# A change to a kernel

A Trainium2 kernel in raw Bass. Each change is traced through the code before it is run; then its result is given, and at the end why.

## The inputs

From the reference program:

~~~python
kernel_name = 'mk_adaln_d1_jaxref_r4_f8030c'
_drawn_inputs = setup_inputs
def setup_inputs(seed: int=0):
    np.random.seed(seed)
    _w = jnp.asarray
    def _L0_attn_setup():
        import jax, jax.numpy as jnp
        import numpy as np
        BATCH, SEQ, D_MODEL, D_STATE = (4, 1024, 512, 256)
        key = jax.random.key(seed)
        kx, kb, kc = jax.random.split(key, 3)
        x = jax.random.normal(kx, (BATCH, SEQ, D_MODEL), dtype=jnp.float32)
        B = jax.random.normal(kb, (D_STATE, D_MODEL), dtype=jnp.float32) * 0.01
        C = jax.random.normal(kc, (D_MODEL, D_STATE), dtype=jnp.float32) * 0.01
        D = jnp.zeros((D_MODEL,), dtype=jnp.float32)
        return {'x': x, 'B': B, 'C': C, 'D': D}
    _L0_attn_in = _L0_attn_setup()
    def _L0_ffn_setup():
        import jax, jax.numpy as jnp
        import numpy as np
        E = 8
        K = 2
        DIM = 512
        INTER = 352
        N_SHARED = 2
        STD = 0.02
        key = jax.random.key(seed)
        ks = jax.random.split(key, 9)
        B, S = (2, 512)
        return {'x': jax.random.normal(ks[0], (B, S, DIM), dtype=jnp.float32), 'gate_w': jax.random.normal(ks[1], (E, DIM), dtype=jnp.float32) * STD, 'router_bias': jnp.zeros((E,), dtype=jnp.float32), 'W1': jax.random.normal(ks[2], (E, DIM, INTER), dtype=jnp.float32) * STD, 'W3': jax.random.normal(ks[3], (E, DIM, INTER), dtype=jnp.float32) * STD, 'W2': jax.random.normal(ks[4], (E, INTER, DIM), dtype=jnp.float32) * STD, 'sw1': jax.random.normal(ks[5], (N_SHARED * INTER, DIM), dtype=jnp.float32) * STD, 'sw3': jax.random.normal(ks[6], (N_SHARED * INTER, DIM), dtype=jnp.float32) * STD, 'sw2': jax.random.normal(ks[7], (DIM, N_SHARED * INTER), dtype=jnp.float32) * STD}
    _L0_ffn_in = _L0_ffn_setup()
    _L0_c = _w((lambda *s: np.random.randn(*s).astype(np.float32) * 0.05)(1, 512))
    _L0_wmod = _w((lambda *s: np.random.randn(*s).astype(np.float32) * 0.05)(512, 6 * 512) * 512 ** (-0.5))
    _d = {'L0_attn_x': _L0_attn_in['x'], 'L0_attn_B': _L0_attn_in['B'], 'L0_attn_C': _L0_attn_in['C'], 'L0_attn_D': _L0_attn_in['D'], 'L0_ffn_gate_w': _L0_ffn_in['gate_w'], 'L0_ffn_router_bias': _L0_ffn_in['router_bias'], 'L0_ffn_W1': _L0_ffn_in['W1'], 'L0_ffn_W3': _L0_ffn_in['W3'], 'L0_ffn_W2': _L0_ffn_in['W2'], 'L0_ffn_sw1': _L0_ffn_in['sw1'], 'L0_ffn_sw3': _L0_ffn_in['sw3'], 'L0_ffn_sw2': _L0_ffn_in['sw2'], 'L0_c': _L0_c, 'L0_wmod': _L0_wmod}
    _x0 = _d['L0_attn_x']
    _d['L0_attn_x'] = jax.random.normal(jax.random.fold_in(jax.random.key(seed), 1), (1, 2048, 512), dtype=_x0.dtype)
    del _x0
    return _d
def setup_inputs(seed=0):
    import zlib
    import numpy as np
    out = dict(_drawn_inputs(seed))
    spreads = {'L0_attn_D': (0.0, 0.325), 'L0_ffn_router_bias': (0.0, 0.8)}
    factors = {'L0_attn_B': 6.532,
     'L0_attn_C': 6.521,
     'L0_ffn_gate_w': 8.0,
     'L0_ffn_W1': 7.96,
     'L0_ffn_W3': 7.806,
     'L0_ffn_W2': 7.794,
     'L0_ffn_sw1': 3.999,
     'L0_ffn_sw3': 3.911,
     'L0_ffn_sw2': 3.904}
    for name, (base, spread) in spreads.items():
        noise = np.random.default_rng([zlib.crc32(name.encode()), seed]).standard_normal(out[name].shape)
        drawn = base * np.exp(spread * noise) if base else spread * noise
        out[name] = jnp.asarray(drawn.astype(out[name].dtype))
    for name, factor in factors.items():
        out[name] = (out[name] * factor).astype(out[name].dtype)
    return out
~~~

## The kernel

This version passes the check below. Parts that the changes do not touch are left out, as marked.

~~~python
from contextlib import ExitStack
import concourse.bass as bass
from concourse import mybir
F32 = mybir.dt.float32
F32R = mybir.dt.float32r
BF16 = mybir.dt.bfloat16
I32 = mybir.dt.int32
U32 = mybir.dt.uint32
ALU = mybir.AluOpType
ACT = mybir.ActivationFunctionType
AX = mybir.AxisListType
P = 128
T, D, N, F, E = 2048, 512, 256, 352, 8
KD, KN = D // P, N // P
NT = T // P
NP = NT // 2
KF = -(-F // P)
FP = KF * P
UP = 2 * F
WSZ = KD * UP + KF * D
WDN = KD * UP
SMAX = 2 * T // P + E
SMIN = 2 * T // P
R = T + P
KR = 20
SHARED_A, SHARED_B = E + 1, E
EPS = 1e-5
BIG = 3.0e38
# ... lines 29 to 35 left out
CW = _at
TB_ROW, TB_OFF, TB_NEED = 0, SMAX, 2 * SMAX
TB_ORDER = 3 * SMAX
TB_FIN = TB_ORDER + E + 2
TB_N = TB_FIN + E + 2
TB_ITERS = TB_N + E
TB_JEND, TB_COFF, TB_CNEED = TB_ITERS + 1, TB_ITERS + 2, TB_ITERS + 3
TB_PAR = TB_ITERS + 4
TBW = TB_PAR + E + 4
def build(nc, x, ccol, wmod, bt, ct, dvec, gwt, rb, w_all, consts, out):
    hs = nc.dram_tensor("hs_rows", (T, D), F32, kind="Internal").ap()
    xs = nc.dram_tensor("xs_rows", (E * R + P, D), F32, kind="Internal").ap()
    ys = nc.dram_tensor("ys_rows", (SMAX * P, D), F32, kind="Internal").ap()
    with ExitStack() as ctx:
        def sb(name, shape, dt=F32):
            return ctx.enter_context(nc.sbuf_tensor(name, shape, dt))
        def sem(name):
            return ctx.enter_context(nc.semaphore(name))
        bank = [ctx.enter_context(nc.psum_tensor(f"bank{i}", [P, 512], F32)) for i in range(8)]
        cst = sb("cst", [P, CW])
        def const(name):
            return cst[:, COL[name][0]:COL[name][1]]
# ... lines 58 to 64 left out
        mods = sb("mods", [P, 6, D])
# ... lines 66 to 78 left out
        zrow = sb("zrow", [P, D])
        tbuf = sb("tbuf", [P, 2, D])
        tmpa = sb("tmpa", [P, 2, D])
# ... lines 82 to 96 left out
        sc = sb("sc", [P, NT, E])
        oh = [sb("oh1", [P, NT, E]), sb("oh2", [P, NT, E])]
        sel = sb("sel", [P, 2, E])
        ra = sb("ra", [P, 2, E])
        rc = sb("rc", [P, 2, E])
        rm = sb("rm", [P, 2])
# ... lines 103 to 116 stand in the diff
        base = sb("base", [P, E])
        ne = sb("ne", [1, E])
        rmt = sb("rmt", [1, E])
        ordn = sb("ordn", [1, E])
        tq = sb("tq", [1, SMAX + 1])
        tqi = sb("tqi", [1, SMAX + 1], I32)
        xah, xal = sb("xah", [P, 2, D], F32R), sb("xal", [P, 2, D], F32R)
        xbh = thi[:, :, :].rearrange("p a b -> p (a b)").rearrange("p (b d) -> p b d", b=2)
        xbl = tlo[:, :, :].rearrange("p a b -> p (a b)").rearrange("p (b d) -> p b d", b=2)
        s1 = sb("s1", [P, F])
        gbuf = sb("gbuf", [P, FP])
        gth, gtl = sb("gth", [P, FP], F32R), sb("gtl", [P, FP], F32R)
# ... lines 129 to 135 stand in the diff
        dbc = st[:, :, :].rearrange("p k n -> p (k n)")
        silb = [gbuf[:, k * P:(k + 1) * P] for k in range(KF)] + [big3[:, 0:P]]
        ring = [x_all[:, NT // 2 + r * KD:NT // 2 + (r + 1) * KD, :] for r in range(2)] + [
            raw[:, r * KD * D:(r + 1) * KD * D].rearrange("p (k n) -> p k n", k=KD) for r in range(2)]
# ... lines 140 to 146 left out
        s_mod = sem("s_mod")
# ... lines 148 to 151 left out
        s_ga, s_gb = sem("s_ga"), sem("s_gb")
# ... lines 153 to 157 left out
        chain = sem("chain")
# ... lines 159 to 169 left out
        s_xa, s_xb, s_xd = sem("s_xa"), sem("s_xb"), sem("s_xd")
# ... lines 171 to 173 left out
        s_h2 = sem("s_h2")
        s_nat = sem("s_nat")
        s_h2T = sem("s_h2T")
        s_xtf = sem("s_xtf")
# ... lines 178 to 190 stand in the diff
            for n in ("xt", "xhi", "xlo", "up", "silu", "g", "gt", "ghi", "glo", "dn", "y", "idx", "g8"):
                q[sec, n] = sem(f"{n}_{sec}")
            q[sec, "xin"] = [sem(f"xin{j}_{sec}") for j in range(2)]
            q[sec, "ydma"] = [sem(f"ydma{j}_{sec}") for j in range(2)]
# ... lines 195 to 198 left out
        def iterations(eng, body, first=0):
            for it in range(first, 4):
                body(it, it, it)
            with eng.Fori(4, NP) as it:
                body(it, 4, NP - 1)
            for it in range(NP, NP + 4):
                body(it, it, it)
        at = [0]
        def value(eng, v):
            if isinstance(v, int):
                return v
            at[0] += 1
            reg = eng.alloc_register(f"value{at[0]}")
            eng.reg_mov(reg, v)
# ... lines 213 to 220 stand in the diff
            with eng.Fori(1, count - 1) as i:
                for j in range(2):
                    step(i, j, False, False)
            for j in range(2):
                step(count - 1, j, False, j == 1)
        @block.sync
        def _(sp):
            wm_v = wmod.rearrange("(k p) (j n) -> j p k n", p=P, j=6)
            x_v = x.rearrange("(g b p) d -> g p b d", b=4, p=P)
            def piece(i):
                if i >= 4:
                    sp.wait_ge(s_mod, i - 3)
# ... lines 233 to 241 left out
            sp.dma_start(dbc, dvec.to_broadcast([P, D])).then_inc(l_attn, 16)
# ... lines 243 to 248 left out
            sp.dma_start(rbias[:, :], rb.to_broadcast([P, E])).then_inc(l_gate, 16)
            sp.wait_ge(s_mod, 6)
# ... lines 251 to 253 left out
            sp.dma_start(ys[SMIN * P:, :].rearrange("(s p) d -> p s d", p=P),
                         zrow[:, :].unsqueeze(1).to_broadcast([P, SMAX - SMIN, D])).then_inc(s_pad, 16)
            sp.dma_start(xs[E * R:, :], zrow[:, :]).then_inc(s_pad, 16)
            def body(it, lo, hi):
                if live(4, lo, hi):
# ... lines 259 to 268 stand in the diff
                    sp.dma_start(hs[bass.ds(p * 2 * P, 2 * P), :].rearrange("(b p) d -> p b d", p=P),
                                 h2[:, :, :]).then_inc(s_nat, 16)
            sp.wait_ge(s_a12, 3)
            sp.wait_ge(s_colT, 1)
            iterations(sp, body)
# ... lines 274 to 291 stand in the diff
                def part(i, j, first):
                    m = 1 - j
                    row = tile_row(i * 2 + (j + 3), i * (2 * P) + (j + 3) * P)
                    sp.wait_ge(q[sec, "xt"], i * 2 + (j + 2))
                    load(sec, m, row)
                    if not first:
# ... lines 298 to 300 left out
                part(0, 0, True)
                part(0, 1, False)
                with sp.Fori(1, count - 2) as i:
                    for j in range(2):
                        part(i, j, False)
                part(count - 2, 0, False)
                store(count - 2, 0)
                store(count - 2, 1)
                for j in range(2):
                    store(count - 1, j)
            def store_y(i, j):
                sp.wait_ge(q["B", "y"], i * 2 + (j + 1))
                sp.dma_start(ys[bass.ds(i * (2 * P) + j * P, P), :], ybuf[:, j, :]).then_inc(q["B", "ydma"][j], 16)
            stream("B", iters, store_y)
            sp.wait_ge(q["B", "xt"], iters * 2)
            for j in range(2):
                load("C", j, j * P)
            def store_out(i, j):
                sp.wait_ge(s_c4, i * 2 + (j + 1))
                sp.dma_start(out[bass.ds(i * (2 * P) + j * P, P), :], ybuf[:, j, :]).then_inc(q["C", "ydma"][j], 16)
            stream("C", NP, store_out)
            for j in range(2):
                sp.wait_ge(q["C", "ydma"][j], 16 * NP)
        @block.gpsimd
        def _(pool):
            pool.memset(eps_t[:, :], EPS).then_inc(pchain, 1)
            pool.memset(mhalf[:, :], -0.5).then_inc(pchain, 1)
            pool.memset(zrow[:, :], 0.0).then_inc(pchain, 1)
            pool.wait_ge(pchain, 3)
            def fetch(row, off, slot_free):
                pool.dma_start(raw[:, :], w_all[bass.ds(row * P, P), :]).then_inc(w_raw, 16)
                slot_free()
                pool.dma_start(whi[:, bass.ds(off, WSZ)], w_all[bass.ds(row * P, P), :],
                               max_dma_last_dim=8192).then_inc(w_hi, 16)
            def low_part(n, off, part):
                if part == 0:
                    pool.wait_ge(w_raw, n * 16 + 16)
                    pool.wait_ge(w_hi, n * 16 + 16)
                a, w = part * (WSZ // 4), WSZ // 4
                ins = pool.tensor_tensor(wlo[:, off + a:off + a + w], raw[:, a:a + w],
                                         whi[:, off + a:off + a + w].bitcast(F32), ALU.subtract)
                if part == 3:
                    ins.then_inc(w_ready, 1)
            def low(n, off):
                pool.wait_ge(w_raw, n * 16 + 16)
# ... lines 346 to 355 stand in the diff
                    for j in range(2):
                        pool.tensor_tensor(tmpa[:, j, :], tmpa[:, j, :], a12[:, 1, :], ALU.add).then_inc(s_xb, 1)
# ... lines 358 to 363 stand in the diff
                    pool.tensor_tensor(ve2[:, :], mv2[:, :, 1], eps_t[:, :], ALU.add).then_inc(s_ve2, 1)
                    pool.wait_ge(s_ve2, p + 1)
                    if lo > 2:
                        pool.wait_ge(s_h2, p * 2)
                    pool.tensor_tensor(rs2[:, :], ve2[:, :], mhalf[:, :], ALU.pow).then_inc(s_rs2, 1)
                if live(0, lo, hi):
                    pool.wait_ge(s_st1, it * 2 + 2)
                    pool.tensor_tensor(ve1[:, :], mv1[:, :, 1], eps_t[:, :], ALU.add).then_inc(s_ve1, 1)
                    pool.wait_ge(s_ve1, it + 1)
# ... lines 373 to 378 stand in the diff
                        pool.wait_ge(q["A", "y"], p * 2 + (j + 1))
                        xt = x_all[:, bass.ds(p * 2 + j, 1), :].rearrange("p a d -> p (a d)")
                        pool.tensor_tensor(xt, xt, fbuf, ALU.add).then_inc(s_fa, 1)
                if live(4, lo, hi):
# ... lines 383 to 404 stand in the diff
                pool.tensor_tensor(cga[:, n, :], cga[:, n, :], mods[:, 2, :], ALU.mult).then_inc(s_cga, 1)
            pool.tensor_tensor(a12[:, 0, :], dbc, mods[:, 2, :], ALU.mult).then_inc(s_a12, 1)
            pool.wait_ge(s_a12, 1)
            pool.tensor_tensor(a12[:, 1, :], a12[:, 0, :], mods[:, 0, :], ALU.mult).then_inc(s_a12, 1)
# ... lines 409 to 416 stand in the diff
            pool.wait_ge(s_tab, 1)
            for j in range(2):
                pool.wait_ge(q["B", "xin"][j], 16)
            jend = table(TB_JEND, 3, E + 2)
            with pool.Fori(2, jend) as n:
                row = table(n + (TB_ORDER - 1), 0, E)
                fin = table(n + (TB_FIN - 2), 0, SMAX)
                off = table(n + (TB_PAR), 0, WSZ)
                pool.wait_ge(w_ready, n)
                fetch(row, off, lambda: (pool.wait_ge(q["A", "dn"], NT), pool.wait_ge(q["B", "dn"], fin)))
                low(n, off)
            iters = pairs_of_b(pool)
            stored = value(pool, iters * 16)
            pool.wait_ge(s_tab, 1)
            for j in range(2):
                pool.wait_ge(q["B", "ydma"][j], stored)
            def gather(i, j, first):
                known, used = value(pool, i * 4 + (2 * j + 2)), None if first else value(pool, i * 2 + (j - 1))
                pool.wait_ge(s_tab, 1)
                pool.wait_ge(q["C", "idx"], known)
                if not first:
                    pool.wait_ge(s_c2, used)
                for k, dst in ((0, tbuf), (1, xtf)):
                    pool.indirect_dma_start(dst[:, j, :], None, ys[:, :],
                                            bass.IndirectOffsetOnAxis(ap=idx[j][k][:, :], axis=0)
# ... lines 442 to 444 left out
            with pool.Fori(1, NP) as i:
# ... lines 446 to 448 left out
        def _(act):
            def hidden(p, j, lo):
# ... lines 451 to 454 left out
                act.activation(s1[:, :], bank[2][:, 0:F], ACT.Silu).then_inc(q["A", "silu"], 1)
# ... lines 456 to 458 left out
                act.activation(gth[:, :], bank[4 + j][:, 0:FP], ACT.Copy).then_inc(q["A", "ghi"], 1)
            def body(it, lo, hi):
                if live(1, lo, hi):
                    p = it - 1
                    act.wait_ge(s_tT, p + 1)
                    if lo > 1:
                        act.wait_ge(s_stp, p)
                    for j in range(2):
                        act.activation(thi[:, :, j * P:j * P + P],
                                       bank[2 + j][:, :].rearrange("p (k m) -> p k m", k=KD),
                                       ACT.Copy).then_inc(s_thi, 1)
                if live(3, lo, hi):
                    p = it - 3
                    act.wait_ge(s_h2T, p + 1)
# ... lines 473 to 478 stand in the diff
                    hidden(p, 0, lo)
                if live(1, lo, hi):
                    p = it - 1
                    act.wait_ge(s_stp, p + 1)
                    if lo > 1:
                        act.wait_ge(s_slo, p)
                    for n in range(KN):
                        act.activation(st[:, n, :], bank[6][:, n * 2 * P:(n + 1) * 2 * P], ACT.Tanh,
                                       bias=bsa[:, n:n + 1]).then_inc(s_tanh, 1)
                    act.wait_ge(s_tanh, p * 2 + 2)
                    if lo > 1:
                        act.wait_ge(s_at, p)
                    act.activation(shi[:, :, :], st[:, :, :], ACT.Copy).then_inc(s_shi, 1)
                if live(3, lo, hi):
                    p = it - 3
                    hidden(p, 1, lo)
                    act.wait_ge(s_gate, p + 1)
                    act.activation(sc[:, bass.ds(p * 2, 2), :],
                                   bank[7][:, 0:2 * E].rearrange("p (b e) -> p b e", b=2),
                                   ACT.Sigmoid).then_inc(s_sc, 1)
            act.wait_ge(l_small, 32)
            act.activation(sil[:, :], c_in[:, :], ACT.Silu).then_inc(s_sil, 1)
            def modulation(i):
                m = WM[i]
                act.wait_ge(s_mod, i + 1)
                act.activation(mods[:, m, :], bank[i % 2][:, :], ACT.Identity,
                               bias=const("ones")[:, 0:1] if m in (1, 4) else zrow[:, 0:1]).then_inc(s_modc, 1)
# ... lines 506 to 508 left out
            act.wait_ge(s_fold, 1)
            act.wait_ge(s_a12, 1)
            body(1, 1, 1)
# ... lines 512 to 517 stand in the diff
            def result(i, j, first):
                act.wait_ge(q["B", "dn"], i * 2 + (j + 1))
                if not first:
                    act.wait_ge(q["B", "ydma"][j], i * 16)
                act.activation(ybuf[:, j, :], bank[5 + j][:, :], ACT.Copy).then_inc(q["B", "y"], 1)
            def section(sec):
                def step(i, j, first, last):
                    if not last:
                        if not first:
# ... lines 527 to 529 left out
                    if not first:
                        act.wait_ge(q[sec, "g"], i * 2 + j)
                    act.activation(s1[:, :], bank[2][:, 0:F], ACT.Silu).then_inc(q[sec, "silu"], 1)
                    act.wait_ge(q[sec, "gt"], i * 2 + (j + 1))
                    if not first:
                        act.wait_ge(q[sec, "dn"], i * 2 + j)
                    act.activation(gth[:, :], bank[4][:, 0:FP], ACT.Copy).then_inc(q[sec, "ghi"], 1)
                    if sec == "B" and not first:
                        result(i - 1 + j, 1 - j, isinstance(i, int) and i <= 1 - j)
                return step
            act.wait_ge(s_stp, NP)
            act.wait_ge(s_tab, 1)
            iters = pairs_of_b(act)
            high("B", 0, 0)
            steps(act, iters, section("B"))
            result(iters - 1, 1, False)
            act.wait_ge(q["B", "g"], iters * 2)
            high("C", 0, 0)
            steps(act, NP, section("C"))
        @block.tensor
        def _(pe):
# ... lines 551 to 557 left out
            def modulation(i):
# ... lines 559 to 564 left out
                mm.then_inc(s_mod, 1)
# ... lines 566 to 615 left out
            def body(it, lo, hi):
# ... lines 617 to 711 left out
            def section(sec, off_of, look_up=None):
                def step(i, j, first, last):
# ... lines 714 to 723 left out
                    if not first:
                        down(sec, i - 1 + j, 1 - j, off_of(1 - j), not (isinstance(i, int) and i <= 1), 5)
                    if look_up and not last:
# ... lines 727 to 732 left out
            def look_up(n, j):
                pe.reg_mov(off_b[j], pe.value_load(ti[0:1, bass.ds(n + TB_OFF, 1)], min_val=0, max_val=WSZ))
                pe.reg_mov(need, pe.value_load(ti[0:1, bass.ds(n + TB_NEED, 1)], min_val=2, max_val=E + 2))
            pe.wait_ge(s_tab, 1)
            iters = pairs_of_b(pe)
            pe.wait_ge(q["A", "y"], NT)
            pe.wait_ge(q["A", "glo"], NT)
            pe.wait_ge(s_tlo, NT)
            pe.wait_ge(s_tanh, NT)
            turn("B", 0, 0)
            look_up(0, 0)
            def looked_up(j):
                return pe.snap(off_b[j], min_val=0, max_val=WSZ)
            steps(pe, iters, section("B", looked_up, look_up))
            down("B", iters - 1, 1, looked_up(1), True, 5)
            off_c = pe.value_load(ti[0:1, TB_COFF:TB_COFF + 1], min_val=0, max_val=WSZ)
            need_c = pe.value_load(ti[0:1, TB_CNEED:TB_CNEED + 1], min_val=2, max_val=E + 2)
            pe.wait_ge(w_ready, need_c)
            pe.wait_ge(q["B", "y"], iters * 2)
            turn("C", 0, 0)
            steps(pe, NP, section("C", lambda j: off_c))
            down("C", NP - 1, 1, off_c, True, 5)
# ... lines 755 to 764 stand in the diff
            dve.wait_ge(s_sil, 1)
            for k in range(KD):
                dve.tensor_scalar(silb[k], const("ones"), sil[:, k:k + 1], None, ALU.mult).then_inc(s_silb, 1)
            def guard(m, t, done):
                g, t1, t2 = mods[:, m, :], t[:, 0, :], t[:, 1, :]
                link(dve.tensor_scalar(t1, g, 0.0, 2.0, ALU.is_ge, ALU.mult))
                link(dve.scalar_tensor_tensor(t2, g, -1.0, g, ALU.mult, ALU.max))
                link(dve.tensor_scalar(t2, t2, 0.25, None, ALU.max))
                dve.scalar_tensor_tensor(g, t1, -1.0, t2, ALU.add, ALU.mult).then_inc(done, 1)
            io, io8 = (const(n).rearrange("p (t e) -> p t e", e=E) for n in ("io", "io8"))
            def product_a(p, j, lo):
# ... lines 776 to 779 left out
                dve.tensor_tensor(gbuf[:, 0:F], s1[:, :], bank[3][:, 0:F], ALU.mult).then_inc(q["A", "g"], 1)
            def low_a(p, j, lo):
                dve.wait_ge(q["A", "ghi"], p * 2 + (j + 1))
                dve.tensor_tensor(gtl[:, :], bank[4 + j][:, 0:FP], gth[:, :].bitcast(F32), ALU.subtract).then_inc(q["A", "glo"], 1)
            def finish_a(p, j, lo):
# ... lines 785 to 787 left out
                dve.tensor_tensor(fbuf, bank[j][:, :], mods[:, 5, :], ALU.mult).then_inc(q["A", "y"], 1)
            def route(it, lo, hi, *which):
# ... lines 790 to 792 left out
                pair = bass.ds(p * 2, 2)
                def of_both(t):
                    return t[:, :].unsqueeze(2).to_broadcast([P, 2, E])
                for n in which:
                    if n == 0:
                        dve.wait_ge(s_sc, p + 1)
                        ins = dve.tensor_tensor(sel[:, :, :], sc[:, pair, :],
                                                rbias[:, :].unsqueeze(1).to_broadcast([P, 2, E]), ALU.add)
# ... lines 801 to 803 left out
                    if n in (1, 7):
                        ins = dve.tensor_reduce(rm[:, :], sel[:, :, :], AX.X, ALU.max)
                    if n in (2, 8):
                        ins = dve.tensor_tensor(ra[:, :, :], sel[:, :, :], of_both(rm), ALU.is_equal)
                    if n in (3, 9):
                        ins = dve.scalar_tensor_tensor(rc[:, :, :], ra[:, :, :], -float(E), io8, ALU.mult, ALU.add)
                    if n in (4, 10):
                        ins = dve.tensor_reduce(ri[:, :], rc[:, :, :], AX.X, ALU.min)
                    if n in (5, 11):
                        ins = dve.tensor_tensor(oh[k if n == 11 else 0][:, pair, :], io, of_both(ri), ALU.is_equal)
                    if n == 6:
                        ins = dve.scalar_tensor_tensor(sel[:, :, :], oh[0][:, pair, :], -BIG, sel[:, :, :],
                                                       ALU.mult, ALU.add)
                    if n == 12:
                        ins = dve.tensor_tensor(mask[:, :, :], oh[0][:, pair, :], oh[1][:, pair, :], ALU.add)
                    if n == 13:
                        dve.wait_ge(s_rank, p + 1)
                        ins = dve.tensor_tensor(rc[:, :, :], bank[7][:, 2 * E:4 * E].rearrange("p (t e) -> p t e", e=E),
                                                rbase[:, :].unsqueeze(1).to_broadcast([P, 2, E]), ALU.add)
                    if n == 14:
                        ins = dve.tensor_tensor(rbase[:, :], bank[7][:, 4 * E:5 * E], rbase[:, :], ALU.add)
                    if n in (15, 17):
                        ins = dve.tensor_tensor(ra[:, :, :], rc[:, :, :], oh[(n - 15) // 2][:, pair, :], ALU.mult)
# ... lines 827 to 835 stand in the diff
                if live(1, lo, hi):
                    p = it - 1
                    dve.wait_ge(s_thi, p * 2 + 2)
# ... lines 839 to 851 left out
                if live(2, lo, hi):
                    p = it - 2
                    dve.wait_ge(s_at, p + 1)
                    dve.wait_ge(s_xd, p + 1)
                    for j in range(2):
                        xt = x_all[:, bass.ds(p * 2 + j, 1), :].rearrange("p a d -> p (a d)")
                        dve.tensor_tensor(xt, bank[j][:, :], xt, ALU.add).then_inc(s_x1, 1)
                route(it, lo, hi, 1)
                if live(0, lo, hi):
                    if lo < 4:
                        dve.wait_ge(l_x[lo // 2], 16)
                    for j in range(2):
                        xt = x_all[:, bass.ds(it * 2 + j, 1), :].rearrange("p a d -> p (a d)")
                        dve.bn_stats(bn1[:, j, :], xt).then_inc(s_bn1, 1)
                route(it, lo, hi, 2)
                if live(2, lo, hi):
                    p = it - 2
                    done = value(dve, p * 2 + 2)
                    dve.wait_ge(l_small, 32)
                    dve.wait_ge(s_x1, done)
# ... lines 872 to 875 left out
                if live(0, lo, hi):
                    done = value(dve, it * 2 + 2)
                    dve.wait_ge(l_small, 32)
                    dve.wait_ge(s_bn1, done)
# ... lines 880 to 882 left out
                if live(2, lo, hi):
                    done = value(dve, (it - 2) * 2 + 2)
                    dve.wait_ge(l_small, 32)
                    dve.wait_ge(s_bn2, done)
# ... lines 887 to 892 left out
                if live(2, lo, hi):
# ... lines 894 to 898 left out
                    for j in range(2):
                        xt = x_all[:, bass.ds(p * 2 + j, 1), :].rearrange("p a d -> p (a d)")
                        dve.scalar_tensor_tensor(h2[:, j, :], xt, mv2[:, j, 0:1], mods[:, 4, :],
                                                 ALU.subtract, ALU.mult).then_inc(s_u, 1)
# ... lines 903 to 908 left out
                if live(2, lo, hi):
# ... lines 910 to 912 left out
                    for j in range(2):
                        dve.scalar_tensor_tensor(h2[:, j, :], h2[:, j, :], rs2[:, j:j + 1], mods[:, 3, :],
                                                 ALU.mult, ALU.add).then_inc(s_h2, 1)
# ... lines 916 to 921 left out
                if live(0, lo, hi):
# ... lines 923 to 926 left out
                    for j in range(2):
                        xt = x_all[:, bass.ds(it * 2 + j, 1), :].rearrange("p a d -> p (a d)")
                        dve.tensor_scalar(tbuf[:, j, :], xt, mv1[:, j, 0:1], rs1[:, j:j + 1],
                                          ALU.subtract, ALU.mult).then_inc(s_t, 1)
# ... lines 931 to 945 left out
            for j in range(2):
                cv = bank[4 + j][:, :].rearrange("p (k m) -> p k m", k=KD)[:, :, 0]
                ins = dve.tensor_copy(cols[:, j, :], cv)
                ins.then_inc(s_cols, 1) if j == 0 else link(ins)
            dve.wait_ge(l_attn, 48)
            for k in range(KD):
                dve.tensor_scalar(bhi[:, k, :], btr[:, k, :], cols[:, 1, k:k + 1], None, ALU.mult).then_inc(s_bhi, 1)
            for k in range(KD):
                dve.wait_ge(s_bhi, k + 1)
                dve.scalar_tensor_tensor(blo[:, k, :], btr[:, k, :], cols[:, 1, k:k + 1],
                                         bhi[:, k, :].bitcast(F32), ALU.mult, ALU.subtract)
            dve.wait_ge(s_modc, 3)
            guard(2, tmpa, s_ga)
            body(0, 0, 0)
# ... lines 960 to 963 left out
            link(dve.tensor_copy(chi[:, :, :], cga[:, :, :]))
            dve.tensor_tensor(clo[:, :, :], cga[:, :, :], chi[:, :, :].bitcast(F32), ALU.subtract).then_inc(s_foldc, 1)
            body(1, 1, 1)
# ... lines 967 to 978 stand in the diff
                body(it, 4, NP - 1)
            for it in range(NP, NP + 4):
                body(it, it, it)
            dve.wait_ge(s_rt, NP * KR)
# ... lines 983 to 1000 stand in the diff
            def per(c, n):
# ... lines 1002 to 1036 stand in the diff
                link(dve.tensor_tensor(base[:, :], cum[:, :], tl[:, :], ALU.subtract))
                link(dve.scalar_tensor_tensor(base[:, :], base[:, :], float(P), const("eoff"),
                                              ALU.mult, ALU.subtract))
                for k in range(2):
                    link(dve.tensor_tensor(ty, oh[k][:, :, :], sc[:, :, :], ALU.mult))
                    link(dve.tensor_reduce(sw[:, k, :], ty, AX.X, ALU.add))
                    link(dve.tensor_tensor(ty, oh[k][:, :, :], base[:, :].unsqueeze(1).to_broadcast([P, NT, E]),
                                           ALU.mult))
                    link(dve.tensor_reduce(yp, ty, AX.X, ALU.add))
                    link(dve.tensor_tensor(pos[:, :, k], pos[:, :, k], yp, ALU.add))
                link(dve.tensor_tensor(den[:, :], sw[:, 0, :], sw[:, 1, :], ALU.add))
                link(dve.tensor_scalar(den[:, :], den[:, :], 1e-12, None, ALU.max))
                link(dve.reciprocal(den[:, :], den[:, :]))
                for k in range(2):
                    link(dve.tensor_tensor(wts[:, :, k], sw[:, k, :], den[:, :], ALU.mult))
# ... lines 1052 to 1055 left out
            def offsets(sec, i, j, first):
                if not first:
                    dve.wait_ge(s_gath[j], i * 32)
                for k in range(2):
                    dve.tensor_copy(idx[j][k][:, :], pos[:, bass.ds(i * 2 + j, 1), k]).then_inc(q[sec, "idx"], 1)
            def finish(sec, i, j, first):
                dve.wait_ge(q[sec, "dn"], i * 2 + (j + 1))
                xt = x_all[:, bass.ds(i * 2 + j, 1), :].rearrange("p a d -> p (a d)")
                if sec == "C":
                    y, n = ybuf[:, j, :], i * 2 + (j + 1)
                    dve.wait_ge(s_gath[j], i * 32 + 32)
                    if not first:
                        dve.wait_ge(q["C", "ydma"][j], i * 16)
                    w = [wts[:, bass.ds(i * 2 + j, 1), k] for k in range(2)]
                    dve.scalar_tensor_tensor(y, tbuf[:, j, :], w[0], bank[5 + j][:, :],
                                             ALU.mult, ALU.add).then_inc(q["C", "y"], 1)
                    dve.wait_ge(q["C", "y"], n)
                    dve.scalar_tensor_tensor(y, xtf[:, j, :], w[1], y, ALU.mult, ALU.add).then_inc(s_c2, 1)
                    dve.wait_ge(s_c2, n)
                    dve.tensor_tensor(y, y, mods[:, 5, :], ALU.mult).then_inc(s_c3, 1)
                    dve.wait_ge(s_c3, n)
                    dve.tensor_tensor(y, y, xt, ALU.add).then_inc(s_c4, 1)
            def section(sec):
                def step(i, j, first, last):
# ... lines 1080 to 1089 left out
                    dve.tensor_tensor(gbuf[:, 0:F], s1[:, :], bank[3][:, 0:F], ALU.mult).then_inc(q[sec, "g"], 1)
# ... lines 1091 to 1098 left out
            dve.wait_ge(s_stp, NP)
            dve.wait_ge(s_at, NP)
            dve.wait_ge(s_tab, 1)
            iters = pairs_of_b(dve)
# ... lines 1103 to 1105 left out
            dve.wait_ge(s_fa, NT)
            for j in range(2):
                dve.wait_ge(q["B", "ydma"][j], iters * 16)
# ... lines 1109 to 1113 left out
def kernel(L0_attn_x, L0_attn_B, L0_attn_C, L0_attn_D, L0_ffn_gate_w, L0_ffn_router_bias, L0_ffn_W1,
# ... lines 1115 to 1128 left out
    s1, s3, s2 = (np.asarray(a) for a in (L0_ffn_sw1, L0_ffn_sw3, L0_ffn_sw2))
# ... lines 1130 to 1133 left out
    const = np.zeros((P, CW), f)
# ... lines 1135 to 1168 left out
~~~

## The check

Each version is built for the chip and then run in the instruction-level simulator with its race detector on. The run must end, and the outputs must be finite and agree with the reference within bounds. A version can fail by a data race, a semaphore race, a deadlock, NaN or inf, wrong values, a read of memory that it has not written, or a refusal by the build. The simulator fills memory that was never written with NaN and refuses most reads of bytes that still belong to an earlier tile. The race detector takes semaphore waits and drains, with what follows from them, as order. Queue order serves between TensorE's matmuls and transposes, except in the row-tile case below; on another engine it does not order a compute instruction's write after an earlier compute instruction's read, whatever the distance. It also counts as data races, when nothing orders them, two engines on one PSUM bank and 32-partition quadrant, reads included; two matmuls from different row tiles of one tiling mode into one bank and quadrant; and two Pool instructions in which different Q7 cores both read or both write the same 16 partitions, the cores being counted from each operand's start partition. A wait on an engine's compute instruction covers its earlier compute instructions. Most reads of SBUF or PSUM bytes last written under another tensor's name are refused, padding included.

## Change 1, to the kernel above

~~~diff
--- before.py
+++ after.py
@@ -103,14 +103,15 @@
         ri = sb("ri", [P, 2])
         mask = sb("mask", [P, 2, E], BF16)
         rbase = sb("rbase", [P, E])
-        idx4 = sb("idx4", [P, 4], U32)
+        idx4 = [sb(f"idx4{b}", [P, 4], U32) for b in range(2)]
         sw = sb("sw", [P, 2, NT])
         den = sb("den", [P, NT])
         wts = sb("wts", [P, NT, 2])
         pos = sb("pos", [P, NT, 2])
         nE = sb("nE", [P, E])
         idx = [[sb(f"idx{j}{k}", [P, 1], U32) for k in range(2)] for j in range(2)]
-        tf = sb("tf", [1, TBW])
+        tr = sb("tr", [1, SMAX])
+        ev = sb("ev", [1, SMAX // 2])
         ti = sb("ti", [1, TBW], I32)
         tl = sb("tl", [P, E])
         cum = sb("cum", [P, E])
@@ -129,7 +130,7 @@
         big3 = sb("big3", [P, SMAX * E + 8])
         xin = h2
         ybuf = tmpa
-        hrow = mods[:, 0:2, :]
+        hrow = [mods[:, 0:2, :], tmpa[:, :, :]]
         fbuf = mods[:, 2, :]
         btr = xtf[:, :, :].rearrange("p b d -> p (b d)").rearrange("p (k n) -> p k n", k=KD)
         cga = h2
@@ -178,13 +179,13 @@
         s_gate = sem("s_gate")
         s_sc = sem("s_sc")
         s_rt = sem("s_rt")
-        s_hrow = sem("s_hrow")
+        s_hrow = [sem("s_hrow"), sem("s_hrow_last")]
         s_fa = sem("s_fa")
         s_scat = sem("s_scat")
         s_rank = sem("s_rank")
         s_pos = sem("s_pos")
-        s_tab = sem("s_tab")
-        s_pad = sem("s_pad")
+        s_cnt, s_row, s_tab = sem("s_cnt"), sem("s_row"), sem("s_tab")
+        s_pad, s_pad_act = sem("s_pad"), sem("s_pad_act")
         w_hi, w_raw, w_ready = sem("w_hi"), sem("w_raw"), sem("w_ready")
         q = {}
         for sec in "ABC":
@@ -213,8 +214,15 @@
             return reg
         def pairs_of_b(eng):
             return eng.value_load(ti[0:1, TB_ITERS:TB_ITERS + 1], min_val=NP - 2, max_val=SMAX // 2 - 2) + 2
+        def is_last(lo):
+            return int(lo == NP + 3)
         def live(lag, lo, hi):
             return lo - lag >= 0 and hi - lag < NP
+        def pad(eng, first, end, done):
+            eng.wait_ge(s_cnt, 1)
+            for e in range(first, end):
+                n = eng.value_load(ti[0:1, TB_N + e:TB_N + e + 1], min_val=0, max_val=T)
+                eng.dma_start(xs[bass.ds(n + e * R, P), :], zrow[:, :]).then_inc(done, 16)
         def steps(eng, count, step):
             for j in range(2):
                 step(0, j, j == 0, False)
@@ -259,10 +267,12 @@
                     p = it - 4
                     left = value(sp, p * 64)
                     sp.wait_ge(s_nat, p * 16 + 16)
-                    if lo > 4 or hi > lo:
+                    if is_last(lo):
+                        sp.wait_ge(s_xd, NP)
+                    elif lo > 4 or hi > lo:
                         sp.wait_ge(s_scat, left)
-                    sp.dma_start(hrow, hs[bass.ds(p * 2 * P, 2 * P), :].rearrange("(b p) d -> p b d", p=P)
-                                 ).then_inc(s_hrow, 16)
+                    sp.dma_start(hrow[is_last(lo)], hs[bass.ds(p * 2 * P, 2 * P), :].rearrange("(b p) d -> p b d", p=P)
+                                 ).then_inc(s_hrow[is_last(lo)], 16)
                 if live(2, lo, hi):
                     p = it - 2
                     sp.wait_ge(s_h2, p * 2 + 2)
@@ -274,18 +284,18 @@
             def load(sec, j, row):
                 src = xs if sec == "B" else hs
                 sp.dma_start(xin[:, j, :], src[bass.ds(row, P), :]).then_inc(q[sec, "xin"][j], 16)
-            sp.wait_ge(s_tab, 1)
-            for e in range(E):
-                n = sp.value_load(ti[0:1, TB_N + e:TB_N + e + 1], min_val=0, max_val=T)
-                sp.dma_start(xs[bass.ds(n + e * R, P), :], zrow[:, :]).then_inc(s_pad, 16)
-            sp.wait_ge(s_pad, 16 * (E + 2))
+            pad(sp, 0, E // 2, s_pad)
+            sp.wait_ge(s_pad, 16 * (E // 2 + 2))
+            sp.wait_ge(s_pad_act, 16 * (E // 2))
             sp.wait_ge(s_scat, 64 * NP)
+            sp.wait_ge(s_row, 1)
             def row_of(n):
                 return sp.value_load(ti[0:1, bass.ds(n + TB_ROW, 1)], min_val=0, max_val=E * R)
-            iters = pairs_of_b(sp)
             sp.wait_ge(s_h2T, NP)
             for j in range(2):
                 load("B", j, row_of(j))
+            sp.wait_ge(s_tab, 1)
+            iters = pairs_of_b(sp)
             def stream(sec, count, store):
                 def tile_row(n, row):
                     return row_of(n) if sec == "B" else row
@@ -346,10 +356,12 @@
                 pool.wait_ge(w_hi, n * 16 + 16)
                 pool.tensor_tensor(wlo[:, bass.ds(off, WSZ)], raw[:, :],
                                    whi[:, bass.ds(off, WSZ)].bitcast(F32), ALU.subtract).then_inc(w_ready, 1)
-            def body(it, lo, hi):
+            def with_d(it, lo, hi):
                 if live(1, lo, hi):
                     p = it - 1
                     pool.wait_ge(s_t, p * 2 + 2)
+                    if lo > 1:
+                        pool.wait_ge(s_xd, p)
                     for j in range(2):
                         pool.tensor_tensor(tmpa[:, j, :], tbuf[:, j, :], a12[:, 0, :], ALU.mult).then_inc(s_xa, 1)
                     pool.wait_ge(s_xa, p * 2 + 2)
@@ -358,6 +370,9 @@
                     pool.wait_ge(s_xb, p * 2 + 2)
                     xp = x_all[:, bass.ds(p * 2, 2), :]
                     pool.tensor_tensor(xp, xp, tmpa[:, :, :], ALU.add).then_inc(s_xd, 1)
+            def body(it, lo, hi):
+                if lo > 1:
+                    with_d(it, lo, hi)
                 if live(2, lo, hi):
                     p = it - 2
                     pool.wait_ge(s_st2, p * 2 + 2)
@@ -373,6 +388,8 @@
                     if lo > 0:
                         pool.wait_ge(s_t, it * 2)
                     pool.tensor_tensor(rs1[:, :], ve1[:, :], mhalf[:, :], ALU.pow).then_inc(s_rs1, 1)
+                if lo == 1:
+                    with_d(it, lo, hi)
                 for stage, j in ((4, 1), (3, 0)):
                     if live(stage, lo, hi):
                         p = it - stage
@@ -383,22 +400,26 @@
                     p = it - 4
                     landed, known = value(pool, p * 16 + 16), value(pool, p * KR + KR)
                     pool.wait_ge(s_fold, 1)
-                    pool.wait_ge(s_hrow, landed)
+                    pool.wait_ge(s_hrow[is_last(lo)], 16 if is_last(lo) else landed)
                     pool.wait_ge(s_rt, known)
                     for j in range(2):
                         for k in range(2):
                             pool.indirect_dma_start(
-                                xs[:, :], bass.IndirectOffsetOnAxis(ap=idx4[:, 2 * j + k:2 * j + k + 1], axis=0),
-                                hrow[:, j, :], None).then_inc(s_scat, 16)
-                if lo in (1, 2):
-                    low_part(0, 0, 2 * lo - 2)
-                    low_part(0, 0, 2 * lo - 1)
+                                xs[:, :], bass.IndirectOffsetOnAxis(ap=idx4[is_last(lo)][:, 2 * j + k:2 * j + k + 1],
+                                                              axis=0),
+                                hrow[is_last(lo)][:, j, :], None).then_inc(s_scat, 16)
+                if lo == 2:
+                    for part in range(4):
+                        low_part(0, 0, part)
                 if lo == hi == 3:
                     pool.wait_ge(w_ready, 1)
                     fetch(0, WSZ, lambda: None)
-                if lo >= NP:
-                    low_part(1, WSZ, lo - NP)
+                if lo in (NP, NP + 1):
+                    low_part(1, WSZ, 2 * (lo - NP))
+                    low_part(1, WSZ, 2 * (lo - NP) + 1)
             body(0, 0, 0)
+            pool.wait_ge(s_mod, 4)
+            fetch(SHARED_A, 0, lambda: None)
             pool.wait_ge(s_ga, 1)
             pool.wait_ge(l_attn, 48)
             for n in range(KN):
@@ -409,8 +430,6 @@
             pool.wait_ge(s_a12, 2)
             pool.tensor_tensor(a12[:, 0, :], a12[:, 0, :], mods[:, 1, :], ALU.mult).then_inc(s_a12, 1)
             pool.wait_ge(s_a12, 3)
-            pool.wait_ge(s_mod, 5)
-            fetch(SHARED_A, 0, lambda: None)
             iterations(pool, body, 1)
             def table(at, low_, high_):
                 return pool.value_load(ti[0:1, bass.ds(at, 1)], min_val=low_, max_val=high_)
@@ -473,6 +492,8 @@
                     if lo > 3:
                         act.wait_ge(q["A", "up"], p * 2)
                         act.wait_ge(s_gate, p)
+                    else:
+                        act.wait_ge(s_gb, 1)
                     for j in range(2):
                         act.activation(xah[:, j, :], bank[4 + j][:, :], ACT.Copy).then_inc(q["A", "xhi"], 1)
                         act.activation(xtf[:, j, :], bank[4 + j][:, :], ACT.Copy).then_inc(s_xtf, 1)
@@ -512,6 +533,7 @@
             for i in range(4, 6):
                 modulation(i)
             iterations(act, body, 2)
+            pad(act, E // 2, E, s_pad_act)
             def high(sec, i, j):
                 act.wait_ge(q[sec, "xt"], i * 2 + (j + 1))
                 act.activation(xbh[:, j, :], bank[j][:, :], ACT.Copy).then_inc(q[sec, "xhi"], 1)
@@ -755,10 +777,11 @@
         @block.vector
         def _(dve):
             count = [0]
-            def link(ins):
+            def link(ins, wait=True):
                 count[0] += 1
                 ins.then_inc(chain, 1)
-                dve.wait_ge(chain, count[0])
+                if wait:
+                    dve.wait_ge(chain, count[0])
             dve.wait_ge(l_small, 32)
             link(dve.tensor_copy(tri_b[:, :], const("tri")))
             link(dve.tensor_copy(ones_b[:, :], const("ones")))
@@ -827,9 +850,9 @@
                     if n in (16, 18):
                         ins = dve.tensor_reduce(pos[:, pair, (n - 16) // 2], ra[:, :, :], AX.X, ALU.add)
                     if n == 19:
-                        if lo > 4 or hi > lo:
+                        if (lo > 4 or hi > lo) and not is_last(lo):
                             dve.wait_ge(s_scat, p * 64)
-                        ins = dve.tensor_scalar(idx4[:, :].rearrange("p (t k) -> p t k", k=2), pos[:, pair, :],
+                        ins = dve.tensor_scalar(idx4[is_last(lo)][:, :].rearrange("p (t k) -> p t k", k=2), pos[:, pair, :],
                                                 0.0, None, ALU.add)
                     ins.then_inc(s_rt, 1)
             def body(it, lo, hi):
@@ -967,12 +990,13 @@
             dve.wait_ge(s_foldc, 1)
             dve.wait_ge(l_gate, 32)
             dve.wait_ge(s_modc, 6)
+            link(dve.memset(gbuf[:, F:FP], 0.0))
+            link(dve.tensor_copy(rbase[:, :], const("eoff")))
+            link(dve.tensor_copy(ti[:, TB_PAR:TB_PAR + E + 4], const("par")[0:1, :]))
+            body(2, 2, 2)
             guard(5, xtf, s_gb)
             dve.wait_ge(s_gb, 1)
-            link(dve.memset(gbuf[:, F:FP], 0.0))
-            link(dve.tensor_copy(rbase[:, :], const("eoff")))
-            for it in range(2, 4):
-                body(it, it, it)
+            body(3, 3, 3)
             for g in range(2, 4):
                 dve.wait_ge(l_x[g], 16)
             with dve.Fori(4, NP) as it:
@@ -983,18 +1007,18 @@
             link(dve.tensor_tensor(nE[:, :], rbase[:, :], const("eoff"), ALU.subtract))
             b3 = big3[:, 0:E * NT].rearrange("p (e t) -> p e t", e=E)
             link(dve.tensor_tensor(b3, nE[:, :].unsqueeze(2).to_broadcast([P, E, NT]),
-                                   const("thr").unsqueeze(1).to_broadcast([P, E, NT]), ALU.is_gt))
-            link(dve.tensor_reduce(tl[:, :], b3, AX.X, ALU.add))
-            link(dve.tensor_tensor_scan(cum[:, :], const("ones")[:, 0:E], tl[:, :], 0.0, ALU.mult, ALU.add))
+                                   const("thr").unsqueeze(1).to_broadcast([P, E, NT]), ALU.is_gt), False)
             r0 = slice(0, 1)
             S, J = SMAX, E + 2
+            dve.tensor_copy(ti[:, TB_N:TB_N + E], nE[r0, :]).then_inc(s_cnt, 1)
+            dve.wait_ge(chain, count[0])
+            link(dve.tensor_reduce(tl[:, :], b3, AX.X, ALU.add))
             one = const("ones")[r0, 0:E]
-            tl0, cum0 = tl[r0, :], cum[r0, :]
-            total = cum[r0, E - 1:E]
-            link(dve.tensor_scalar(ne[:, :], tl0, 1.0, None, ALU.min))
-            link(dve.tensor_copy(ne[:, 0:1], one[:, 0:1]))
+            tl0 = tl[r0, :]
+            total, last = cum[r0, E - 1:E], ordn[:, E - 1:E]
+            link(dve.tensor_scalar(ne[:, :], tl0, 1.0, None, ALU.min), False)
+            link(dve.tensor_tensor_scan(cum[:, :], const("ones")[:, 0:E], tl[:, :], 0.0, ALU.mult, ALU.add), False)
             link(dve.tensor_scalar(rmt[:, :], tl0, -float(P), float(R), ALU.mult, ALU.add))
-            link(dve.tensor_tensor_scan(ordn[:, :], one, ne[:, :], 0.0, ALU.mult, ALU.add))
             steps_c = const("steps")[r0, :]
             def over(v, n):
                 return v[r0, :].unsqueeze(1).to_broadcast([1, n, E])
@@ -1002,35 +1026,36 @@
                 return c.unsqueeze(2).to_broadcast([1, n, E])
             ge = big3[r0, 0:S * E].rearrange("o (s e) -> o s e", e=E)
             state = st[:, :, :].rearrange("p a b -> p (a b)")
-            tmp3 = state[r0, 0:S * E].rearrange("o (s e) -> o s e", e=E)
+            rows, nums = (t[r0, 0:S * E].rearrange("o (s e) -> o s e", e=E) for t in (state, s1))
+            done, used = (state[r0, S * E + n * J * E:S * E + (n + 1) * J * E].rearrange("o (s e) -> o s e", e=E)
+                          for n in range(2))
+            link(dve.tensor_copy(ne[:, 0:1], one[:, 0:1]), False)
             link(dve.tensor_tensor(ge, per(steps_c, S), over(cum, S), ALU.is_ge))
-            link(dve.tensor_tensor(tmp3, ge, over(ne, S), ALU.mult))
-            link(dve.tensor_reduce(tq[:, 0:S], tmp3, AX.X, ALU.add))
-            link(dve.tensor_copy(tq[:, S:S + 1], ordn[:, E - 1:E]))
-            link(dve.tensor_scalar(tf[:, TB_NEED:TB_NEED + S], tq[:, 0:S], 2.0, None, ALU.add))
-            link(dve.tensor_scalar(tqi[:, :], tq[:, :], 1.0, None, ALU.add))
-            link(dve.tensor_scalar(tqi[:, :], tqi[:, :], 1, None, ALU.bitwise_and))
-            link(dve.tensor_scalar(tf[:, TB_OFF:TB_OFF + S], tqi[:, 0:S], float(WSZ), None, ALU.mult))
-            link(dve.tensor_scalar(tf[:, TB_COFF:TB_COFF + 1], tqi[:, S:S + 1], float(WSZ), None, ALU.mult))
-            link(dve.tensor_scalar(tf[:, TB_CNEED:TB_CNEED + 1], ordn[:, E - 1:E], 2.0, None, ALU.add))
-            link(dve.tensor_scalar(tf[:, TB_JEND:TB_JEND + 1], ordn[:, E - 1:E], 2.0, None, ALU.add))
-            link(dve.tensor_tensor(tmp3, ge, over(rmt, S), ALU.mult))
-            link(dve.tensor_reduce(tq[:, 0:S], tmp3, AX.X, ALU.add))
-            link(dve.scalar_tensor_tensor(tf[:, TB_ROW:TB_ROW + S], steps_c, float(P), tq[:, 0:S],
-                                          ALU.mult, ALU.add))
-            link(dve.tensor_copy(tf[:, TB_N:TB_N + E], nE[r0, :]))
-            o3 = big3[r0, 0:J * E].rearrange("o (s e) -> o s e", e=E)
-            link(dve.tensor_tensor(o3, over(ordn, J), per(const("jseq")[r0, :], J), ALU.is_lt))
-            link(dve.tensor_reduce(tf[:, TB_ORDER:TB_ORDER + J], o3, AX.X, ALU.add))
-            link(dve.tensor_tensor(o3, over(ordn, J), per(const("jseq0")[r0, :], J), ALU.is_le))
-            link(dve.tensor_tensor(o3, o3, over(tl, J), ALU.mult))
-            link(dve.tensor_reduce(tf[:, TB_FIN:TB_FIN + J], o3, AX.X, ALU.add))
-            ev = big3[r0, 0:S // 2]
-            link(dve.tensor_scalar(ev, const("even")[r0, :], total, None, ALU.is_lt))
-            link(dve.tensor_reduce(tq[:, 0:1], ev, AX.X, ALU.add))
-            link(dve.tensor_scalar(tf[:, TB_ITERS:TB_ITERS + 1], tq[:, 0:1], -2.0, None, ALU.add))
-            link(dve.tensor_copy(tf[:, TB_PAR:TB_PAR + J + 2], const("par")[r0, :]))
-            dve.tensor_copy(ti[:, :], tf[:, :]).then_inc(s_tab, 1)
+            link(dve.tensor_tensor_scan(ordn[:, :], one, ne[:, :], 0.0, ALU.mult, ALU.add), False)
+            link(dve.tensor_tensor(rows, ge, over(rmt, S), ALU.mult), False)
+            link(dve.tensor_tensor(nums, ge, over(ne, S), ALU.mult))
+            link(dve.tensor_reduce(tr[:, :], rows, AX.X, ALU.add), False)
+            link(dve.tensor_reduce(tq[:, 0:S], nums, AX.X, ALU.add), False)
+            link(dve.tensor_copy(tq[:, S:S + 1], last))
+            dve.scalar_tensor_tensor(ti[:, TB_ROW:TB_ROW + S], steps_c, float(P), tr[:, :],
+                                     ALU.mult, ALU.add).then_inc(s_row, 1)
+            link(dve.tensor_scalar(tqi[:, :], tq[:, :], 1.0, None, ALU.add), False)
+            link(dve.tensor_scalar(ti[:, TB_NEED:TB_NEED + S], tq[:, 0:S], 2.0, None, ALU.add), False)
+            link(dve.tensor_scalar(ev[:, :], const("even")[r0, :], total, None, ALU.is_lt))
+            link(dve.tensor_scalar(tqi[:, :], tqi[:, :], 1, None, ALU.bitwise_and), False)
+            link(dve.tensor_reduce(tr[:, 0:1], ev[:, :], AX.X, ALU.add), False)
+            link(dve.tensor_tensor(done, over(ordn, J), per(const("jseq")[r0, :], J), ALU.is_lt), False)
+            link(dve.tensor_tensor(used, over(ordn, J), per(const("jseq0")[r0, :], J), ALU.is_le))
+            link(dve.tensor_scalar(ti[:, TB_OFF:TB_OFF + S], tqi[:, 0:S], float(WSZ), None, ALU.mult), False)
+            link(dve.tensor_scalar(ti[:, TB_COFF:TB_COFF + 1], tqi[:, S:S + 1], float(WSZ), None, ALU.mult), False)
+            link(dve.tensor_scalar(ti[:, TB_ITERS:TB_ITERS + 1], tr[:, 0:1], -2.0, None, ALU.add), False)
+            link(dve.tensor_scalar(ti[:, TB_CNEED:TB_CNEED + 1], last, 2.0, None, ALU.add), False)
+            link(dve.tensor_scalar(ti[:, TB_JEND:TB_JEND + 1], last, 2.0, None, ALU.add), False)
+            link(dve.tensor_tensor(used, used, over(tl, J), ALU.mult))
+            link(dve.tensor_reduce(tr[:, 1:1 + J], done, AX.X, ALU.add), False)
+            link(dve.tensor_reduce(tr[:, 1 + J:1 + 2 * J], used, AX.X, ALU.add))
+            dve.tensor_copy(ti[:, TB_ORDER:TB_ORDER + J], tr[:, 1:1 + J])
+            dve.tensor_copy(ti[:, TB_FIN:TB_FIN + J], tr[:, 1 + J:1 + 2 * J]).then_inc(s_tab, 1)
             def routed():
                 ty = state[:, 0:NT * E].rearrange("p (t e) -> p t e", e=E)
                 yp = state[:, NT * E:NT * E + NT]
~~~

### Trace

1. Hunks in order.
 - `idx4` becomes two tensors; `tf` goes; `tr` [1,40] and `ev` [1,20] come.
 - `hrow` gains a second buffer, `tmpa`.
 - Semaphores `s_hrow_last`, `s_cnt`, `s_row` and `s_pad_act` are new.
 - `is_last` and `pad` are new.
 - SP: the last `hrow` load waits on `s_xd`; pads are split between SP and ACT; the first B loads hang on `s_row`.
 - Pool: `with_d` is split out, moved at `lo == 1`, with a new `s_xd` wait; the scatter picks buffers by `is_last`; `low_part` is regrouped; the first `fetch` moves up to `s_mod` 4.
 - ACT: a wait on `s_gb` at `lo == 3`, and `pad` for experts 4 to 7.
 - DVE: `link` may skip its wait; route step 19 picks its `idx4`; `guard(5, xtf, s_gb)` follows `body(2)`; the table is rewritten into `ti`, `tr`, `s1` and `st`.

2. Constants: NP = 8, NT = 16, SMAX = S = 40, J = 10, WSZ = 4352. `iterations` runs 0 to 3, a loop with lo = 4 and hi = 7, then 8 to 11. `is_last` is 1 only at lo = 11, where p = 7. TBW is 164, so removing `tf` frees 656 bytes, while `tr` and `ev` take 240 and the extra `idx4` 16. Space is no concern. The names `idx40` and `idx41` do not meet `idx00` to `idx11`.

3. Is `tmpa` free when the last `hrow` load lands in it? Pool's `with_d` writes it for p = 0 to 7, the last at it = 8, ending with `.then_inc(s_xd, 1)`. SP waits `sp.wait_ge(s_xd, NP)`, that is 8, covering every earlier Pool access. `guard(2, tmpa, s_ga)` is older still. The next user is `ybuf`, written by ACT in `result` after `q["B","dn"]`; that follows SP's first B load, behind `sp.wait_ge(s_scat, 64 * NP)`. Closed.

4. Counts on the row loads: `s_hrow[0]` receives 7 × 16 = 112, and its waits run 16 to 112. `s_hrow[1]` receives 16 and is waited at 16. Pool no longer asks for 128. Matches.

5. Can the two scatter batches now in flight confuse `s_scat`? At p = 6, SP and DVE both wait for 384 before batch 6 can be issued, since Pool needs both `s_hrow` and `s_rt` for it. So 384 can only come from batches 0 to 5. No wait at 448 remains, and 512 needs every increment. Batch 7 reads `idx4[1]`, written once and covered by `s_rt` 160. Its rows differ from batch 6's, as rows within one batch already differ. No race.

6. Pads: `ti[:, TB_N...]` is copied from the final `nE`, with `.then_inc(s_cnt, 1)`. Each pad covers rows e·R+n to e·R+n+127, above the scattered rows of expert e and below (e+1)·R, since n ≤ T. Pads from both queues are disjoint from each other and from `xs[E * R:]`. `zrow` was written before `pchain` 3, and `s_cnt` follows Pool's later results through DVE. SP then waits `s_pad` at 16 × 6 (two earlier DMAs plus four) and `s_pad_act` at 64. The ACT queue may issue a DMA; the Trainium skill's DMA page lists SP and ACT as HWDGE issuers. ACT blocks on `s_cnt` only after its iterations, so DVE does not need it there. No cycle.

7. Are reads of `ti` racing with DVE's further writes? The pads read TB_N columns after `s_cnt`. `row_of(0)` and `row_of(1)` read columns 0 and 1 after `s_row`. Later DVE writes go to other columns. `pairs_of_b(sp)` and the dynamic rows come after `s_tab`. Every column of `ti` is filled: ROW, OFF, NEED, ORDER, FIN, N, ITERS, JEND, COFF, CNEED, and PAR early from `const("par")`.

8. The table with skipped waits. The Trainium skill's VectorE page says DRAIN does not make a same-engine read after write safe, and the race detector takes semaphore waits and drains, with what follows from them, as order, so each dependence needs a wait or an explicit drain.
 - `b3` is unwaited, then `dve.wait_ge(chain, count[0])` precedes the reduce to `tl`.
 - `ne`, `cum` and `rmt` read `tl`; the wait after `rmt` covers all three.
 - The `ne[:, 0:1]` copy is covered by the wait after `ge`, before `ordn` and `nums` read it.
 - `rows`, `nums` and `ordn` are covered by the wait after `nums`.
 - `tr` and `tq` are covered by the wait after `tq[:, S:S + 1]`, before the ROW write.
 - `tqi` plus 1 and `ev` are covered by the wait after `ev`, which also covers ROW's read of `tr` before `tr[:, 0:1]` is rewritten.
 - The masked `tqi`, `tr[:, 0:1]`, `done` and `used` are covered by the wait after `used`.
 - The in-place `used` product is waited, then both reduces, the second waited, then ORDER and FIN. `s_tab` sits on the last instruction and covers the earlier ones.

9. Extents: `rows` uses 320 of `st`'s 512 columns, `done` and `used` end at 480. `nums` uses 320 of `s1`'s 352. `tr` is used up to 21 of 40. The outputs to int32 are small exact integers; the largest is 4352 or a row below 2^24.

10. Is `s1` still in use by section A when `nums` writes it? ACT's silu results are read by DVE in `product_a`, behind which DVE has waited on later instructions (`s_rt` 160, then chain). ACT's next `s1` write is in section B, after `act.wait_ge(s_tab, 1)`. `st` was already scratch at that point. Closed.

11. `guard(5, xtf, s_gb)` now runs after `body(2)`, whose `h2` lets PE and ACT reach p = 0 of the FFN. ACT's write to `xtf` at lo = 3 would meet the guard's scratch, but `act.wait_ge(s_gb, 1)` stands in front of it. Could this hang? ACT's `thi` for it = 3 precedes that wait, and DVE's `body(2)` needs only ACT results with lag 1, from ACT's `body(2)`. DVE's own wait `dve.wait_ge(s_gb, 1)` precedes `body(3)`. No cycle in the printed lines.

12. Pool at lo = 1: `rs1` for it = 1 waits `s_st1` at 4, which DVE produces before its `s_t` writes to `tbuf`. Pool then reads `tbuf` in `with_d(0)`. If DVE holds `s_t` of it = 1 for `s_xa`, that now follows `rs1` without needing `s_t` of it = 1. `pool.wait_ge(s_xd, p)` names Pool's own earlier increments and orders `tmpa`'s rewrite. Sound.

13. `low_part(0, ...)` runs all four parts at lo = 2, raising `w_ready` to 1 before lo = 3 waits for it and refetches `raw`. For n = 1 the parts are 0, 1 at lo = 8 and 2, 3 at lo = 9, giving `w_ready` 2 before the loop's `wait_ge(w_ready, 2)`.

14. The early fetch overwrites `raw` at `s_mod` 4. `ring` slots 2 and 3 lie in `raw`; the wait `s_mod >= i - 3` for pieces 4 and 5 fits slots 0 and 1, in `x_all`. Pieces 2 and 3 are consumed at `s_mod` 4, so the weaker wait suffices. Could PE's fourth modulation sit behind the fold, which needs Pool's `cga`? PE's order is left out. ACT takes modulations 4 and 5 after `act.wait_ge(s_fold, 1)`, which points to 0 to 3 coming before it. No printed line shows a cycle.

15. No fault was found. The riskiest new access is the last row load into `tmpa`, closed by `sp.wait_ge(s_xd, NP)`. The residual doubt is the unseen PE order behind `pool.wait_ge(s_mod, 4)`. The forecast is a pass.

Verdict before the run: it passes the check (chance of passing: 86 in 100).

### Result

The version passed the check.

## Why change 1 passed

A near version failed with a semaphore race:

~~~text
SemaphoreRace: Pool (I-795) waits for semaphore $156 s_hrow >= 112, which can be met by SP (I-134) (incremented it to 112) and also by SP (I-137) (incremented it to 128): on hardware the wait may pass after either.
~~~

From that version to this one:

~~~diff
--- before.py
+++ after.py
@@ -180,5 +180,5 @@
         s_sc = sem("s_sc")
         s_rt = sem("s_rt")
-        s_hrow = sem("s_hrow")
+        s_hrow = [sem("s_hrow"), sem("s_hrow_last")]
         s_fa = sem("s_fa")
         s_scat = sem("s_scat")
@@ -273,5 +273,5 @@
                         sp.wait_ge(s_scat, left)
                     sp.dma_start(hrow[is_last(lo)], hs[bass.ds(p * 2 * P, 2 * P), :].rearrange("(b p) d -> p b d", p=P)
-                                 ).then_inc(s_hrow, 16)
+                                 ).then_inc(s_hrow[is_last(lo)], 16)
                 if live(2, lo, hi):
                     p = it - 2
@@ -401,5 +401,5 @@
                     landed, known = value(pool, p * 16 + 16), value(pool, p * KR + KR)
                     pool.wait_ge(s_fold, 1)
-                    pool.wait_ge(s_hrow, landed)
+                    pool.wait_ge(s_hrow[is_last(lo)], 16 if is_last(lo) else landed)
                     pool.wait_ge(s_rt, known)
                     for j in range(2):
~~~

The easiest place to break is the last row load. It no longer sits behind `sp.wait_ge(s_scat, left)`, but behind `sp.wait_ge(s_xd, NP)`. Pool raises `s_xd` to 8 at it = 8, while its wait for load 6 comes at it = 10, so load 7 can be in flight together with load 6.

Loads 0 to 6 still follow one another: load p waits for `s_scat` at p × 64, and scatter p − 1 is issued after Pool's wait for load p − 1. The old kernel had this for load 7 too, at 448.

In the near version both loads incremented one `s_hrow`. Its message names that pair: the wait at 112 can be met by the increment to 112 or the one to 128. The lines that differ give load 7 its own `s_hrow[1]`, waited at 16, so `s_hrow[0]` ends at 112 and only load 6 completes that value.

The deciding rule is in the message and in the Trainium skill's DMA page: a DMA's engines finish independently, so two DMAs in flight sharing a semaphore can fill the count early. By that page Pool could scatter rows of load 6 that had not landed; the chip was not run.

The trace in hindsight. The forecast was right. Step 4 decided it, with step 5 for the scatters: 112 and 16 recount correctly, and no wait on `s_scat` at 448 remains. Step 9 is wrong that `tr` is used up to 21 of 40: the row sums written to `tr[:, :]` fill all 40 columns, which still fit. Step 4 checked totals only; it did not say that load 7 may overlap load 6, nor that `s_scat` orders loads 0 to 6, so the danger of a shared semaphore stayed unstated. Step 15 named `tmpa` as the riskiest access, where the near run points to the completion semaphore. Step 14 rested on PE's modulation order, which is left out; the pass settles that doubt for the simulator.

To carry over. When a change drops the wait that kept two DMAs on one semaphore from being in flight together, check each intermediate wait on that semaphore, not only the new buffer; where such a wait can be met by either DMA, the overlapping DMA needs its own semaphore or another order, or the wait has to ask for the total.
